# Two perceiver layers with cross-attention, windowed self-attention and expert feed-forwards

A Trainium2 kernel in Tile, and a series of changes to it. Each change is traced through the code, then its result is given.

The context arrives as NCH chunks of 512 positions, 49 in the input of the check; keys and values of the first `NPRE` = 9 chunks are made early with the seven products of `seven` and parked in the DRAM tiles `kv_d`, while those of the other chunks, `late`, are made during the cross-attention. That attention walks `sequence`, which mixes restored and late chunks; each chunk has four sub-blocks of two halves (`qp`), so halves 0 to 7 belong to chunk 0 and halves 8 to 15 to `late[0]`. After each half `fill` advances the products to `plan[n]`, a line laid above all points of `due`, and the values of a sub-block are read by `scaled` one sub-block later. Six PSUM banks come from the list `ring` through `take` and `give`, two more from tag `ac`, and `homes` tracks three key tiles, two of tag `kT` and one of tag `kTp`. Tile sets the semaphores and frees a slot after its tile's last access, and in the walk over `sequence` `queue <<` keeps the marked instructions of an engine in program order.

## The inputs

The reference program's inputs, by name, type and shape:

~~~text
x: float32 [1, 256, 512]
ctx_1024: float32 [1, 25088, 512]
L0_xattn_W: float32 [512, 1024]
L0_xattn_b: float32 [512]
L0_attn_Wqkv: float32 [1536, 512]
L0_attn_bqkv: float32 [1536]
L0_attn_Wo: float32 [512, 512]
L0_attn_bo: float32 [512]
L0_ffn_gate_w: float32 [16, 512]
L0_ffn_gate_bias: float32 [16]
L0_ffn_w1: float32 [16, 384, 512]
L0_ffn_w2: float32 [16, 512, 384]
L0_ffn_w3: float32 [16, 384, 512]
L0_ffn_ws1: float32 [384, 512]
L0_ffn_ws2: float32 [512, 384]
L0_ffn_ws3: float32 [384, 512]
L1_xattn_Wq: float32 [512, 512]
L1_xattn_bq: float32 [512]
L1_xattn_Wk: float32 [512, 512]
L1_xattn_bk: float32 [512]
L1_xattn_Wv: float32 [512, 512]
L1_xattn_bv: float32 [512]
L1_xattn_Wo: float32 [512, 512]
L1_xattn_bo: float32 [512]
L1_attn_w_qkv: float32 [512, 1536]
L1_attn_b_qkv: float32 [1536]
L1_attn_w_o: float32 [512, 512]
L1_attn_b_o: float32 [512]
L1_ffn_gate_w: float32 [512, 8]
L1_ffn_gate_b: float32 [8]
L1_ffn_w1: float32 [8, 512, 2048]
L1_ffn_b1: float32 [8, 2048]
L1_ffn_w2: float32 [8, 2048, 512]
L1_ffn_b2: float32 [8, 512]
L1_ffn_ln_g: float32 [512]
L1_ffn_ln_b: float32 [512]
~~~

## The kernel

This version passes the check below.

~~~python
import math
from contextlib import ExitStack
import concourse.bass as bass
import concourse.tile as tile
from concourse import mybir
from concourse.masks import make_identity
from concourse._compat import with_exitstack
F32 = mybir.dt.float32
AF = mybir.ActivationFunctionType
ALU = mybir.AluOpType
AX = mybir.AxisListType
PSUM = bass.MemoryType.PSUM
P = 128
D = 512
NT = 256
T = NT // P
DC = D // P
H = 16
HD = D // H
Q = H // 4
JC = 512
SUB = JC // P
NPRE = 9
LN_EPS = 1e-5
SCALE = 1.0 / math.sqrt(HD)
HB = D // 2
(R_L0X_B, R_L0A_BV, R_L0A_BO, R_L1X_BV, R_L1X_BO, R_L1A_BV, R_L1A_BO, R_LN_G, R_LN_B) = range(9)
C_L0A_BQ, C_L0A_BK, C_L1X_BQ, C_L1X_BK, C_L1A_BQ, C_L1A_BK = range(6)
NCOLS = 6
@with_exitstack
def perceiver_kernel(
    ctx: ExitStack,
    tc: tile.TileContext,
    x_d, ctx_d, rows_d, cols_d, gate_rows_d,
    l0x_w_d, l0a_wqkv_d, l0a_wo_d, l0g_w_d, l0e_d,
    l1x_w_d, l1a_wqkv_d, l1a_wo_d, l1g_w_d, l1e_d, l1b1_d, l1b2_d,
    out_d,
):
    nc = tc.nc
    NCH = ctx_d.shape[0]
    NE0 = l0e_d.shape[0] - 1
    I0 = 384
    IC0 = I0 // P
    NE1, NHF = l1e_d.shape[0], l1e_d.shape[1]
    FH = l1b1_d.shape[2] // NHF * P
    FC = FH // P
    const = ctx.enter_context(tc.tile_pool(name="const", bufs=1))
    work = ctx.enter_context(tc.tile_pool(name="work", bufs=2))
    small = ctx.enter_context(tc.tile_pool(name="small", bufs=4))
    psum = ctx.enter_context(tc.tile_pool(name="psum", bufs=2, space=PSUM))
    ring = [f"b{k}" for k in range(6)]
    def take(what, shape=None):
        home = ring.pop(0)
        return psum.tile(shape or [P, 512], F32, tag=home, name=f"ps_{what}", bufs=1), home
    def give(home):
        ring.append(home)
    def ps_mm(shape=None):
        tile, home = take("mm", shape)
        give(home)
        return tile
    ps_sc = ps_mm
    def ps_ac(shape=None):
        return psum.tile(shape or [P, 512], F32, tag="ac", name="ps_ac", bufs=2)
    ctx_scope = ExitStack()
    kvp = ctx_scope.enter_context(tc.tile_pool(name="kvp", bufs=3, side="right"))
    dram = ctx_scope.enter_context(
        tc.tile_pool(name="dram", bufs=1, space=bass.MemoryType.DRAM)
    )
    early_scope = ExitStack()
    early = early_scope.enter_context(tc.tile_pool(name="early", bufs=2, side="right"))
    l0_scope = ExitStack()
    l0 = l0_scope.enter_context(tc.tile_pool(name="l0", bufs=1))
    x = const.tile([P, T, D], F32, name="x")
    nc.sync.dma_start(out=x, in_=x_d.rearrange("(t p) d -> p t d", p=P))
    rows = {}
    def load_rows(pool, first, last):
        part = pool.tile([P, last + 1 - first, D], F32, name=f"rows{first}")
        nc.gpsimd.dma_start(out=part, in_=rows_d[first : last + 1].partition_broadcast(P))
        for k in range(first, last + 1):
            rows[k] = part[:, k - first, :]
    load_rows(kvp, R_L1X_BV, R_L1X_BO)
    grow = const.tile([P, NE0 + NE1], F32, name="grow")
    nc.gpsimd.dma_start(out=grow, in_=gate_rows_d.partition_broadcast(P))
    cols = const.tile([P, NCOLS, DC], F32, name="cols")
    nc.gpsimd.dma_start(out=cols, in_=cols_d)
    l0g_w = const.tile([P, DC, NE0], F32, name="l0g_w")
    nc.gpsimd.dma_start(out=l0g_w, in_=l0g_w_d)
    l1g_w = const.tile([P, DC, NE1], F32, name="l1g_w")
    nc.gpsimd.dma_start(out=l1g_w, in_=l1g_w_d)
    l1b1 = const.tile([P, NE1, NHF * FC], F32, name="l1b1")
    nc.gpsimd.dma_start(out=l1b1, in_=l1b1_d)
    ident = const.tile([P, P], F32, name="ident")
    make_identity(nc, ident)
    eps = const.tile([P, 1], F32, name="eps")
    nc.vector.memset(eps, LN_EPS)
    tri = const.tile([P, NE0, NE0], F32, name="tri")
    nc.gpsimd.memset(tri, 1.0)
    nc.gpsimd.affine_select(
        out=tri, in_=tri, compare_op=ALU.is_ge, fill=0.0, base=-1,
        pattern=[[1, NE0], [-1, NE0]], channel_multiplier=0,
    )
    band = const.tile([P, 2 * P], F32, name="band")
    nc.gpsimd.memset(band, 0.0)
    nc.gpsimd.affine_select(
        out=band, in_=band, compare_op=ALU.is_ge, fill=-1e30, base=-1,
        pattern=[[1, 2 * P]], channel_multiplier=-1,
    )
    nc.gpsimd.affine_select(
        out=band, in_=band, compare_op=ALU.is_ge, fill=-1e30, base=P,
        pattern=[[-1, 2 * P]], channel_multiplier=1,
    )
    halves = const.tile([P, P], F32, name="halves")
    nc.gpsimd.memset(halves, 0.0)
    nc.gpsimd.memset(halves[0:64, 64:128], -9e15)
    nc.gpsimd.memset(halves[64:128, 0:64], -9e15)
    class InOrder:
        def __lshift__(self, ins):
            tc.keep_in_program_order(ins)
    queue = InOrder()
    def norm_stats(src):
        st = small.tile([P, 6], F32, tag="bn_st", name="bn_st")
        nc.vector.bn_stats(out=st, in_=src)
        mv = small.tile([P, 2], F32, tag="bn_mv", name="bn_mv")
        nc.vector.bn_aggr(out=mv, in_=st)
        sd = small.tile([P, 1], F32, tag="bn_sd", name="bn_sd")
        nc.scalar.activation(sd, mv[:, 1:2], AF.Sqrt, bias=eps)
        rs = small.tile([P, 1], F32, tag="bn_rs", name="bn_rs")
        nc.vector.reciprocal(rs, sd)
        return mv[:, 0:1], rs
    def norm_T(roll=0, fill=None):
        xT = work.tile([P, DC, NT], F32, tag="xT", name="xT", bufs=1)
        for t in range(T):
            mean, rs = norm_stats(x[:, t, :])
            xn = work.tile([P, D], F32, tag="xn", name="xn")
            nc.vector.tensor_scalar(xn, x[:, t, :], mean, rs, ALU.subtract, ALU.mult)
            if t == 0 and fill:
                fill(2)
            tp = ps_mm([P, DC, P])
            for dc in range(DC):
                queue << nc.tensor.transpose(tp[:, dc, :], xn[:, dc * P : (dc + 1) * P], ident)
            at = (t * P - roll) % NT
            first = min(P, NT - at)
            nc.vector.tensor_copy(xT[:, :, at : at + first], tp[:, :, :first])
            if first < P:
                nc.vector.tensor_copy(xT[:, :, : P - first], tp[:, :, first:])
        return xT
    def add_rows(t, ps, row):
        tmp = work.tile([P, D], F32, tag="tmp", name="tmp")
        nc.vector.tensor_add(tmp, ps, rows[row])
        nc.vector.tensor_add(x[:, t, :], x[:, t, :], tmp)
    def feature_major(res, w, f0, xT, col, scale=None):
        for fc in range(DC):
            ps = ps_mm([P, NT])
            for dc in range(DC):
                queue << nc.tensor.matmul(
                    ps, w[:, dc, f0 + fc * P : f0 + (fc + 1) * P], xT[:, dc, :],
                    start=dc == 0, stop=dc == DC - 1,
                )
            b = cols[:, col, fc : fc + 1]
            if scale is None:
                nc.vector.tensor_scalar(res[:, fc, :], ps, b, None, ALU.add)
            else:
                nc.vector.tensor_scalar(res[:, fc, :], ps, b, scale, ALU.add, ALU.mult)
    def project_out(oT, w, row):
        for t in range(T):
            ps = ps_mm()
            for dc in range(DC):
                queue << nc.tensor.matmul(
                    ps, oT[:, dc, t * P : (t + 1) * P], w[:, dc, :],
                    start=dc == 0, stop=dc == DC - 1,
                )
            add_rows(t, ps, row)
    def self_attention(xT, wo, col_q, row_v, row_o, blocks, load_qkv, roll=0, fill=None):
        fill = fill or (lambda n: None)
        with tc.tile_pool(name="sa", bufs=1) as sa:
            v = sa.tile([P, T, D], F32, name="v_sa")
            oT = sa.tile([P, DC, NT], F32, name="oT")
            qT = sa.tile([P, DC, NT], F32, name="qT_sa")
            kT = sa.tile([P, DC, NT], F32, name="kT_sa")
            with tc.tile_pool(name="saw", bufs=1) as saw:
                wqkv = load_qkv(saw)
                xT = xT()
                feature_major(qT, wqkv, 0, xT, col_q)
                feature_major(kT, wqkv, D, xT, col_q + 1)
                for t in range(T):
                    ps = ps_mm()
                    for dc in range(DC):
                        queue << nc.tensor.matmul(
                            ps, xT[:, dc, t * P : (t + 1) * P], wqkv[:, dc, 2 * D : 3 * D],
                            start=dc == 0, stop=dc == DC - 1,
                        )
                    nc.vector.tensor_add(v[:, t, :], ps, rows[row_v])
            with tc.tile_pool(name="sas", bufs=2) as sas:
                attention_blocks(sas, qT, kT, v, oT, blocks, roll, fill)
            fill(1)
            project_out(oT, wo, row_o)
    def attention_blocks(sas, qT, kT, v, oT, blocks, roll, fill):
        def weights(t, qp):
            keys, mask = blocks[t]
            k0, nk = keys[0] * P, len(keys) * P
            mask_b = mask.unsqueeze(1).to_broadcast([P, 2, nk])
            sc = [ps_sc([P, 2, 256]) for _ in range(4)]
            for i in range(2):
                for r in range(4):
                    part = slice(32 * r, 32 * r + 32)
                    queue << nc.tensor.matmul(
                        sc[r][:, i, :nk],
                        qT[part, 2 * qp + i, t * P : (t + 1) * P],
                        kT[part, 2 * qp + i, k0 : k0 + nk],
                        start=True, stop=True,
                    )
            e = sas.tile([P, 4, 2, nk], F32, tag="e_sa", name="e_sa", padded_shape=[P, 4, 2, 256])
            nm = small.tile([P, 4, 2], F32, tag="nm_sa", name="nm_sa")
            sm = small.tile([P, 4, 2], F32, tag="sm_sa", name="sm_sa")
            for r in range(4):
                s = sas.tile([P, 2, nk], F32, tag="s_sa", name="s_sa", padded_shape=[P, 2, 256])
                nc.vector.scalar_tensor_tensor(
                    s, sc[r][:, :, :nk], SCALE, mask_b, ALU.mult, ALU.add
                )
                nc.vector.tensor_reduce(nm[:, r, :], s, AX.X, ALU.max, negate=True)
                for i in range(2):
                    nc.scalar.activation(
                        e[:, r, i, :], s[:, i, :], AF.Exp, bias=nm[:, r, i : i + 1],
                        accum_out=sm[:, r, i : i + 1],
                    )
            rc = small.tile([P, 4, 2], F32, tag="rc_sa", name="rc_sa")
            nc.vector.reciprocal(rc, sm)
            for r in range(4):
                nc.vector.tensor_mul(
                    e[:, r], e[:, r], rc[:, r].unsqueeze(2).to_broadcast([P, 2, nk])
                )
            return e
        def attend(t, qp, e):
            keys, _ = blocks[t]
            pT = sas.tile([P, 4, 2, 2, P], F32, tag="pT", name="pT", bufs=1)
            for r in range(4):
                tp = ps_ac([P, 2, 2, P])
                for i in range(2):
                    for kb in range(len(keys)):
                        queue << nc.tensor.transpose(tp[:, i, kb, :], e[:, r, i, kb * P : (kb + 1) * P], ident)
                nc.any.tensor_copy(pT[:, r, :, : len(keys), :], tp[:, :, : len(keys), :])
            av = ps_mm([P, 2, P])
            for i in range(2):
                for kb, kt in enumerate(keys):
                    for r in range(4):
                        h = 4 * (2 * qp + i) + r
                        queue << nc.tensor.matmul(
                            av[32 * r : 32 * r + 32, i, :],
                            v[:, kt, h * HD : (h + 1) * HD],
                            pT[:, r, i, kb, :],
                            start=kb == 0 and i == 0, stop=kb == len(keys) - 1,
                            skip_group_check=True,
                        )
            at = (t * P + roll) % NT
            first = min(P, NT - at)
            q2 = slice(2 * qp, 2 * qp + 2)
            nc.vector.tensor_copy(oT[:, q2, at : at + first], av[:, :, :first])
            if first < P:
                nc.vector.tensor_copy(oT[:, q2, : P - first], av[:, :, first:])
        pending = None
        for t in range(T):
            for qp in range(Q // 2):
                e = weights(t, qp)
                fill(2 if pending is None else 1)
                if pending is not None:
                    attend(*pending)
                pending = (t, qp, e)
        fill(1)
        attend(*pending)
    def top_k_mask(vals, n, k):
        other = vals.unsqueeze(1).to_broadcast([P, n, n])
        own = vals.unsqueeze(2).to_broadcast([P, n, n])
        gt = work.tile([P, n, n], F32, tag="tk_gt", name="tk_gt")
        nc.vector.tensor_tensor(gt, other, own, ALU.is_gt)
        eq = work.tile([P, n, n], F32, tag="tk_eq", name="tk_eq")
        nc.vector.tensor_tensor(eq, other, own, ALU.is_equal)
        nc.vector.tensor_mul(eq, eq, tri[:, :n, :n])
        nc.vector.tensor_add(gt, gt, eq)
        rank = small.tile([P, n], F32, tag="tk_rank", name="tk_rank")
        nc.vector.tensor_reduce(rank, gt, AX.X, ALU.add)
        mask = small.tile([P, n], F32, tag="tk_mask", name="tk_mask")
        nc.vector.tensor_scalar(mask, rank, float(k), None, ALU.is_lt)
        return mask
    def gate_logits(xT, t, w, n):
        ps = ps_mm([P, n])
        for dc in range(DC):
            queue << nc.tensor.matmul(
                ps, xT[:, dc, t * P : (t + 1) * P], w[:, dc, :],
                start=dc == 0, stop=dc == DC - 1,
            )
        return ps
    def quarter(t, i, j):
        return t[:, 2 * i : 2 * i + 2, HB * j : HB * (j + 1)]
    wq7 = kvp.tile([P, 2, 7, 2, HB], F32, name="wq7", bufs=1)
    W_A11, W_A12, W_A22, W_S1, W_S2, W_S3, W_S4 = range(7)
    def load_weights(k, matrix):
        for j, part in ((0, W_A11), (1, W_A12)):
            nc.sync.dma_start(out=wq7[:, k, part], in_=l1x_w_d[:, matrix, 2 * j : 2 * j + 2, :HB])
        a21 = early.tile([P, 2, HB], F32, tag="a21", name="a21")
        nc.sync.dma_start(out=a21, in_=l1x_w_d[:, matrix, 0:2, HB:])
        nc.sync.dma_start(out=wq7[:, k, W_A22], in_=l1x_w_d[:, matrix, 2:4, HB:])
        w = wq7[:, k]
        nc.vector.tensor_add(w[:, W_S1], a21, w[:, W_A22])
        nc.vector.tensor_sub(w[:, W_S2], w[:, W_S1], w[:, W_A11])
        nc.vector.tensor_sub(w[:, W_S3], w[:, W_A11], a21)
        nc.vector.tensor_sub(w[:, W_S4], w[:, W_A12], w[:, W_S2])
    def key_bias(i):
        return cols[:, C_L1X_BK, 2 * i : 2 * i + 2].unsqueeze(2).to_broadcast([P, 2, HB])
    def value_bias(i):
        return rows[R_L1X_BV][:, HB * i : HB * (i + 1)].unsqueeze(1).to_broadcast([P, 2, HB])
    dbk = kvp.tile([P, 2], F32, name="dbk", bufs=1)
    nc.vector.tensor_sub(dbk, cols[:, C_L1X_BK, 2:4], cols[:, C_L1X_BK, 0:2])
    dbv = kvp.tile([P, HB], F32, name="dbv", bufs=1)
    nc.vector.tensor_sub(dbv, rows[R_L1X_BV][:, HB:], rows[R_L1X_BV][:, :HB])
    def chunk_sums(ct):
        ts = kvp.tile([P, 4, 2, HB], F32, tag="ts", name="ts", bufs=2)
        def steps():
            b11, b12, b21, b22 = (quarter(ct, i, j) for i in range(2) for j in range(2))
            for k, (a, b) in enumerate(((b12, b11), (b22, ts[:, 0]), (b22, b12), (ts[:, 1], b21))):
                queue << nc.gpsimd.tensor_sub(ts[:, k], a, b)
                yield
        return ts, steps()
    def seven(ct, ts, out, is_key):
        w = wq7[:, 0 if is_key else 1]
        def times(a, b):
            ps, home = take("kv", [P, 2, HB])
            fixed, moving = (w[:, a], b) if is_key else (b, w[:, a])
            for m in range(2):
                for d in range(2):
                    queue << nc.tensor.matmul(
                        ps[:, m, :], fixed[:, d, m * P : (m + 1) * P], moving[:, d, :],
                        start=d == 0, stop=d == 1,
                    )
            return ps, home
        def c(i, j):
            return quarter(out, i, j) if is_key else quarter(out, j, i)
        bias, more = (key_bias(0), dbk.unsqueeze(2)) if is_key else (value_bias(0), dbv.unsqueeze(1))
        c11, c12, c21, c22 = c(0, 0), c(0, 1), c(1, 0), c(1, 1)
        for a, b, uses in (
            (W_A11, quarter(ct, 0, 0), ((c11, bias),)),
            (W_S2, ts[:, 1], ((c12, c11),)),
            (W_A12, quarter(ct, 1, 0), ((c11, c11),)),
            (W_S3, ts[:, 2], ((c21, c21),)),
            (W_S1, ts[:, 0], ((c22, c21), (c12, c12))),
            (W_S4, quarter(ct, 1, 1), ((c12, c12),)),
            (W_A22, ts[:, 3], ((c21, c21),)),
        ):
            ps, home = times(a, b)
            for to, old in uses:
                queue << nc.vector.tensor_tensor(
                    to, old, ps, ALU.subtract if a == W_A22 else ALU.add
                )
            if a == W_S2:
                queue << nc.gpsimd.tensor_add(c21, c12, more.to_broadcast([P, 2, HB]))
            give(home)
            yield
    csum = const.tile([P, DC, NCH], F32, name="csum")
    kv_d = [dram.tile([2, P, DC * JC], F32, name=f"kv{c}") for c in range(NPRE)]
    summed = set()
    def chunk_sum(c, ct):
        if c in summed:
            return
        summed.add(c)
        if c % 3 == 0:
            nc.vector.tensor_reduce(csum[:, :, c], ct, AX.X, ALU.add)
        else:
            for dc in range(DC):
                junk = early.tile([P, JC], F32, tag="junk", name="junk")
                nc.scalar.activation(junk, ct[:, dc, :], AF.Identity, accum_out=csum[:, dc, c : c + 1])
    def load_sum(c):
        ct = kvp.tile([P, DC, JC], F32, tag="ct", name="ct")
        nc.sync.dma_start(out=ct, in_=ctx_d[c])
        chunk_sum(c, ct)
    def early_load(c):
        if c < FIRST:
            ct = early.tile([P, DC, JC], F32, tag="ck", name="ck")
        else:
            ct = kvp.tile([P, DC, JC], F32, tag="ct", name="ct")
        nc.sync.dma_start(out=ct, in_=ctx_d[c])
        chunk_sum(c, ct)
        ts, steps = chunk_sums(ct)
        for _ in steps:
            pass
        return ct, ts
    def early_chunk(c, ct, ts):
        kT = kvp.tile([P, DC, JC], F32, tag="kT", name="kT", bufs=2)
        yield from seven(ct, ts, kT, True)
        nc.gpsimd.dma_start(out=kv_d[c][0], in_=kT.rearrange("p c j -> p (c j)"))
        v = kvp.tile([P, SUB, D], F32, tag="v", name="v", bufs=2)
        yield from seven(ct, ts, v, False)
        nc.gpsimd.dma_start(out=kv_d[c][1], in_=v.rearrange("p s d -> p (s d)"))
    FIRST = 7
    load_weights(0, 1)
    first = [early_load(0)]
    load_weights(1, 2)
    load_rows(l0, R_L0X_B, R_L0A_BO)
    first.append(early_load(1))
    rest = list(range(FIRST, NCH))
    for c in range(FIRST):
        units = early_chunk(c, *first[c])
        n = min(8, len(rest)) if c + 1 < FIRST else len(rest)
        for k in range(14):
            for c2 in rest[n * k // 14 : n * (k + 1) // 14]:
                load_sum(c2)
            next(units, 0)
        for _ in units:
            pass
        rest = rest[n:]
        if c + 2 < FIRST:
            first.append(early_load(c + 2))
    early_scope.close()
    def early_rest():
        for c in range(FIRST, NPRE):
            yield from early_chunk(c, *early_load(c))
    unmade = early_rest()
    def early_fill(n):
        for _ in range(2 * n):
            next(unmade, 0)
    l0a_scope = ExitStack()
    l0w = l0a_scope.enter_context(tc.tile_pool(name="l0w", bufs=1))
    l0a_wo = l0w.tile([P, DC, D], F32, name="l0a_wo")
    with tc.tile_pool(name="l0xw", bufs=1) as l0xw:
        l0x_w = l0xw.tile([P, 2 * DC, D], F32, name="l0x_w")
        nc.sync.dma_start(out=l0x_w, in_=l0x_w_d)
        nc.sync.dma_start(out=l0a_wo, in_=l0a_wo_d)
        cmean = const.tile([P, DC], F32, name="cmean")
        nc.vector.tensor_reduce(cmean, csum, AX.X, ALU.add)
        nc.vector.tensor_scalar(cmean, cmean, 1.0 / (NCH * JC), None, ALU.mult)
        cmean_b = l0xw.tile([P, DC, P], F32, name="cmean_b")
        nc.vector.tensor_copy(cmean_b, cmean.unsqueeze(2).to_broadcast([P, DC, P]))
        xT = norm_T()
        pss = [ps_mm() for _ in range(T)]
        for k in range(2 * DC):
            for t in range(T):
                lhsT = xT[:, k, t * P : (t + 1) * P] if k < DC else cmean_b[:, k - DC, :]
                queue << nc.tensor.matmul(pss[t], lhsT, l0x_w[:, k, :], start=k == 0, stop=k == 2 * DC - 1)
        for t in range(T):
            add_rows(t, pss[t], R_L0X_B)
    def l0a_qkv(pool):
        w = pool.tile([P, DC, 3 * D], F32, name="l0a_wqkv")
        nc.sync.dma_start(out=w, in_=l0a_wqkv_d)
        return w
    self_attention(
        lambda: norm_T(fill=early_fill), l0a_wo, C_L0A_BQ, R_L0A_BV, R_L0A_BO,
        [([0], band[:, P:]), ([0, 1], band)], l0a_qkv, fill=early_fill,
    )
    l0a_scope.close()
    l0_scope.close()
    moe_scope = ExitStack()
    moe0 = moe_scope.enter_context(tc.tile_pool(name="moe0", bufs=2))
    xT = norm_T(fill=early_fill)
    early_fill(NPRE * 7)
    comb = []
    for t in range(T):
        ps = gate_logits(xT, t, l0g_w, NE0)
        score = small.tile([P, NE0], F32, tag="score", name="score")
        nc.scalar.activation(score, ps, AF.Sigmoid)
        sb = small.tile([P, NE0], F32, tag="sb", name="sb")
        nc.vector.tensor_add(sb, score, grow[:, :NE0])
        g = sb.rearrange("p (g e) -> p g e", g=4)
        pair = small.tile([P, 4, 6], F32, tag="pair", name="pair")
        nc.vector.tensor_add(pair[:, :, 0:3], g[:, :, 0:3], g[:, :, 1:4])
        nc.vector.tensor_add(pair[:, :, 3:5], g[:, :, 0:2], g[:, :, 2:4])
        nc.vector.tensor_add(pair[:, :, 5:6], g[:, :, 0:1], g[:, :, 3:4])
        gs = small.tile([P, 4], F32, tag="gs", name="gs")
        nc.vector.tensor_reduce(gs, pair, AX.X, ALU.max)
        gm = top_k_mask(gs, 4, 2)
        low = small.tile([P, 4], F32, tag="low", name="low")
        nc.vector.tensor_scalar(low, gm, 1.0, 1e30, ALU.subtract, ALU.mult)
        m = small.tile([P, NE0], F32, tag="msk", name="msk")
        m3 = m.rearrange("p (g e) -> p g e", g=4)
        nc.vector.tensor_mul(m3, g, gm.unsqueeze(2).to_broadcast([P, 4, 4]))
        nc.vector.tensor_add(m3, m3, low.unsqueeze(2).to_broadcast([P, 4, 4]))
        sel = top_k_mask(m, NE0, 4)
        w = small.tile([P, NE0], F32, tag="w0", name="w0")
        nc.vector.tensor_mul(w, score, sel)
        den = small.tile([P, 1], F32, tag="den", name="den")
        nc.vector.tensor_reduce(den, w, AX.X, ALU.add)
        nc.vector.tensor_scalar(den, den, 1e-20, None, ALU.add)
        nc.vector.reciprocal(den, den)
        cb = const.tile([P, NE0], F32, name=f"comb{t}")
        nc.vector.tensor_scalar(cb, w, den, 2.5, ALU.mult, ALU.mult)
        comb.append(cb)
    def moe0_out(e, hT, wt):
        w2 = wt[:, 2 * DC * I0 :].rearrange("p (i h) -> p i h", h=D)
        for t in range(T):
            ps = ps_ac()
            for ic in range(IC0):
                queue << nc.tensor.matmul(
                    ps, hT[:, ic, t * P : (t + 1) * P], w2[:, ic, :],
                    start=ic == 0, stop=ic == IC0 - 1,
                )
            if e < NE0:
                nc.vector.scalar_tensor_tensor(
                    x[:, t, :], ps, comb[t][:, e : e + 1], x[:, t, :], ALU.mult, ALU.add
                )
            else:
                nc.vector.tensor_add(x[:, t, :], x[:, t, :], ps)
    pending = None
    for e in range(NE0 + 1):
        wt = moe0.tile([P, 2 * DC * I0 + IC0 * D], F32, tag="we0", name="we0", bufs=3)
        nc.sync.dma_start(out=wt, in_=l0e_d[e])
        w1 = wt[:, : DC * I0].rearrange("p (c i) -> p c i", c=DC)
        w3 = wt[:, DC * I0 : 2 * DC * I0].rearrange("p (c i) -> p c i", c=DC)
        hT = moe0.tile([P, IC0, NT], F32, tag="hT0", name="hT0")
        for ic in range(IC0):
            gu = ps_sc([P, 2, NT])
            for k, wk in enumerate((w1, w3)):
                for dc in range(DC):
                    queue << nc.tensor.matmul(
                        gu[:, k, :], wk[:, dc, ic * P : (ic + 1) * P], xT[:, dc, :],
                        start=dc == 0, stop=dc == DC - 1,
                    )
            sg = moe0.tile([P, NT], F32, tag="sg", name="sg")
            nc.scalar.activation(sg, gu[:, 0, :], AF.Silu)
            nc.vector.tensor_mul(hT[:, ic, :], sg, gu[:, 1, :])
        if pending is not None:
            moe0_out(*pending)
        pending = (e, hT, wt)
    moe0_out(*pending)
    moe_scope.close()
    with tc.tile_pool(name="xa", bufs=2) as xa:
        e_like = xa.tile([P, H // 2, NT], F32, tag="e", name="wq", bufs=4)
        wq = e_like.rearrange("p a b -> p (a b)").rearrange("p (c d) -> p c d", c=DC)
        nc.sync.dma_start(out=wq, in_=l1x_w_d[:, 0])
        late = list(range(NPRE, NCH))
        sequence, n = [], 0
        for k in range(NCH):
            if n * NCH <= k * NPRE and n < NPRE:
                sequence.append(n)
                n += 1
            else:
                sequence.append(late[k - n])
        cts, kTs, vs_of = {}, {}, {}
        homes = {("kT", k): None for k in range(2)} | {("kTp", 0): None}
        def key_tile(c):
            home = next(h for h in homes if homes[h] is None)
            homes[home] = c
            if home[0] == "kT":
                kTs[c] = kvp.tile([P, DC, JC], F32, tag="kT", name="kT", bufs=2)
            else:
                kTs[c] = xa.tile([P, DC, JC], F32, tag="kTp", name="kTp", bufs=1)
        def finished(c):
            homes[next(h for h in homes if homes[h] == c)] = None
        made = set()
        def load(k):
            if k < len(late):
                cts[k] = kvp.tile([P, DC, JC], F32, tag="ct", name="ct")
                nc.sync.dma_start(out=cts[k], in_=ctx_d[late[k]])
        def projections():
            load(0)
            load(1)
            ts, steps = chunk_sums(cts[0])
            for _ in steps:
                pass
            for k, c in enumerate(late):
                if k == 0:
                    key_tile(c)
                    for n, step in enumerate(seven(cts[k], ts, kTs[c], True)):
                        if n == 6:
                            made.add(("k", c))
                        yield step
                load(k + 2)
                if k + 1 < len(late):
                    next_ts, steps = chunk_sums(cts[k + 1])
                v = kvp.tile([P, SUB, D], F32, tag="v", name="v", bufs=2)
                for s in range(SUB):
                    vs_of[c, s] = v[:, s, :]
                for n, step in enumerate(seven(cts[k], ts, v, False)):
                    next(steps, 0)
                    if n == 6:
                        made.add(("v", c))
                    yield step
                if k + 1 < len(late):
                    ts, c = next_ts, late[k + 1]
                    key_tile(c)
                    for n, step in enumerate(seven(cts[k + 1], ts, kTs[c], True)):
                        if n == 6:
                            made.add(("k", c))
                        yield step
        stream = projections()
        total, done = 14 * len(late), 0
        def fill(upto):
            nonlocal done
            while done < upto and next(stream, 0) is None:
                done += 1
        fill(7)
        qT = xa.tile([P, DC, NT], F32, name="qT", bufs=1)
        feature_major(qT, wq, 0, norm_T(), C_L1X_BQ, SCALE)
        acc = [ps_ac([P, 2, NT]) for _ in range(2)]
        def restore(c):
            key_tile(c)
            nc.sync.dma_start(out=kTs[c].rearrange("p c j -> p (c j)"), in_=kv_d[c][0])
            vp = xa.tile([P, SUB, D], F32, tag="vp", name="vp", bufs=1)
            nc.sync.dma_start(out=vp.rearrange("p s d -> p (s d)"), in_=kv_d[c][1])
            for s in range(SUB):
                vs_of[c, s] = vp[:, s, :]
        def scores(c, s, qp, e, nm, sm, first):
            sc, homes_of = zip(*(take("sc", [P, 2, NT]) for _ in range(4)))
            for i in range(2):
                for r in range(4):
                    part = slice(32 * r, 32 * r + 32)
                    queue << nc.tensor.matmul(
                        sc[r][:, i, :],
                        kTs[c][part, 2 * qp + i, s * P : (s + 1) * P],
                        qT[part, 2 * qp + i, :],
                        start=True, stop=True,
                    )
            first()
            for r in range(4):
                queue << nc.vector.tensor_reduce(
                    nm[:, 2 * qp : 2 * qp + 2, r], sc[r], AX.X, ALU.max, negate=True
                )
                for i in range(2):
                    q = 2 * qp + i
                    queue << nc.scalar.activation(
                        e[:, 4 * i + r, :], sc[r][:, i, :], AF.Exp,
                        bias=nm[:, q, r : r + 1], accum_out=sm[:, q, r : r + 1],
                    )
                if r < 2:
                    give(homes_of[r])
            return homes_of[2:]
        def attend(first, last, qp, es, v):
            for i in range(2):
                for r in range(4):
                    h = 4 * (2 * qp + i) + r
                    queue << nc.tensor.matmul(
                        acc[qp][32 * r : 32 * r + 32, i, :],
                        v[:, h * HD : (h + 1) * HD], es[qp][:, 4 * i + r, :],
                        start=first and i == 0, stop=last, skip_group_check=True,
                    )
        def inverse(sm):
            rc = small.tile([P, H], F32, tag="rc", name="rc")
            queue << nc.vector.reciprocal(rc, sm.rearrange("p q r -> p (q r)"))
            return rc
        def scaled(c, s, rc):
            vs = xa.tile([P, D], F32, tag="vs", name="vs", bufs=3)
            queue << nc.gpsimd.tensor_mul(
                vs.rearrange("p (h d) -> p h d", h=H),
                vs_of[c, s].rearrange("p (h d) -> p h d", h=H),
                rc.unsqueeze(2).to_broadcast([P, H, HD]),
            )
            return vs
        halves_of = NCH * SUB * 2
        due = [(0, done), (halves_of, total)]
        for at, c in enumerate(sequence):
            if c >= NPRE:
                k = 14 * (c - NPRE)
                due += [(2 * SUB * at, k + 7), (2 * SUB * at + 2, k + 14)]
        plan, at = [done], due[0]
        while at[0] < halves_of:
            slope, to = max(((d[1] - at[1]) / (d[0] - at[0]), d) for d in due if d[0] > at[0])
            plan += [math.ceil(at[1] + slope * k) for k in range(1, to[0] - at[0] + 1)]
            at = to
        pending, n = None, 0
        restore(sequence[0])
        for c, following in zip(sequence, [*sequence[1:], None]):
            for s in range(SUB):
                if s == SUB - 1 and following is not None and following < NPRE:
                    restore(following)
                assert c < NPRE or ("k", c) in made
                nm = small.tile([P, Q, 4], F32, tag="nm", name="nm")
                sm = small.tile([P, Q, 4], F32, tag="sm", name="sm")
                es = []
                for qp in range(2):
                    e = xa.tile([P, H // 2, NT], F32, tag="e", name="e", bufs=4)
                    es.append(e)
                    def first():
                        if qp == 0 and pending is not None:
                            pc, ps, psm = pending[2]
                            pending[1][1] = scaled(pc, ps, inverse(psm))
                    last = scores(c, s, qp, e, nm, sm, first)
                    n += 1
                    fill(min(plan[n], done + 1))
                    give(last[0])
                    fill(plan[n])
                    give(last[1])
                    assert qp == 0 or c < NPRE or ("v", c) in made
                    if pending is not None:
                        attend(*pending[0], qp, *pending[1])
                pending = ((n == 2, n == halves_of), [es, None], [c, s, sm])
            finished(c)
        pc, ps, psm = pending[2]
        pending[1][1] = scaled(pc, ps, inverse(psm))
        for qp in range(2):
            attend(*pending[0], qp, *pending[1])
        wo = kvp.tile([P, DC, JC], F32, tag="ct", name="wo")
        nc.sync.dma_start(out=wo, in_=l1x_w_d[:, 3])
        oT = xa.tile([P, DC, NT], F32, tag="oT", name="oT", bufs=1)
        for qp in range(2):
            queue << nc.vector.tensor_copy(oT[:, 2 * qp : 2 * qp + 2, :], acc[qp])
        project_out(oT, wo, R_L1X_BO)
    ctx_scope.close()
    late_pool = ctx.enter_context(tc.tile_pool(name="late", bufs=1))
    load_rows(late_pool, R_L1A_BV, R_LN_B)
    l1b2 = late_pool.tile([NE1, D], F32, name="l1b2")
    nc.gpsimd.dma_start(out=l1b2, in_=l1b2_d)
    ffn_scope = ExitStack()
    ffn = ffn_scope.enter_context(tc.tile_pool(name="ffn", bufs=2, side="right"))
    with tc.tile_pool(name="l1a", bufs=1) as l1a:
        l1a_wo = l1a.tile([P, DC, D], F32, name="l1a_wo")
        nc.sync.dma_start(out=l1a_wo, in_=l1a_wo_d)
        def l1a_qkv(pool):
            w = pool.tile([P, DC, 3 * D], F32, name="l1a_wqkv")
            nc.sync.dma_start(out=w, in_=l1a_wqkv_d)
            return w
        self_attention(
            lambda: norm_T(roll=64), l1a_wo, C_L1A_BQ, R_L1A_BV, R_L1A_BO,
            [([0], halves), ([1], halves)], l1a_qkv, roll=64,
        )
    xT = norm_T()
    probs = []
    y = late_pool.tile([P, T, D], F32, name="y")
    for t in range(T):
        ps = gate_logits(xT, t, l1g_w, NE1)
        lg = small.tile([P, NE1], F32, tag="lg", name="lg")
        nc.vector.tensor_add(lg, ps, grow[:, NE0:])
        nc.vector.tensor_scalar(lg, lg, 1.0 / 0.9, None, ALU.mult)
        keep = top_k_mask(lg, NE1, 2)
        nm = small.tile([P, 1], F32, tag="nm1", name="nm1")
        nc.vector.tensor_reduce(nm, lg, AX.X, ALU.max, negate=True)
        ex = small.tile([P, NE1], F32, tag="ex", name="ex")
        nc.scalar.activation(ex, lg, AF.Exp, bias=nm)
        nc.vector.tensor_mul(ex, ex, keep)
        sm = small.tile([P, 1], F32, tag="sm1", name="sm1")
        nc.vector.tensor_reduce(sm, ex, AX.X, ALU.add)
        nc.vector.reciprocal(sm, sm)
        pr = const.tile([P, NE1], F32, name=f"probs{t}")
        nc.vector.tensor_scalar(pr, ex, sm, None, ALU.mult)
        probs.append(pr)
        tp = ps_mm([NE1, P])
        queue << nc.tensor.transpose(tp, pr, ident)
        prT = small.tile([NE1, P], F32, tag="prT", name="prT")
        nc.vector.tensor_copy(prT, tp)
        ps = ps_mm()
        queue << nc.tensor.matmul(ps, prT, l1b2, start=True, stop=True)
        nc.vector.tensor_copy(y[:, t, :], ps)
    def ffn_out(e, hT, wt):
        w2 = wt[:, DC * FH :].rearrange("p (f h) -> p f h", h=D)
        for t in range(T):
            ps = ps_ac()
            for fc in range(FC):
                queue << nc.tensor.matmul(
                    ps, hT[:, fc, t * P : (t + 1) * P], w2[:, fc, :],
                    start=fc == 0, stop=fc == FC - 1,
                )
            nc.vector.scalar_tensor_tensor(
                y[:, t, :], ps, probs[t][:, e : e + 1], y[:, t, :], ALU.mult, ALU.add
            )
    pending = None
    for e in range(NE1):
        for hf in range(NHF):
            wt = ffn.tile([P, DC * FH + FC * D], F32, tag="we1", name="we1", bufs=4)
            nc.sync.dma_start(out=wt, in_=l1e_d[e, hf])
            w1 = wt[:, : DC * FH].rearrange("p (c f) -> p c f", c=DC)
            hT = ffn.tile([P, FC, NT], F32, tag="hT1", name="hT1")
            for fc in range(FC):
                ps = ps_sc([P, NT])
                for dc in range(DC):
                    queue << nc.tensor.matmul(
                        ps, w1[:, dc, fc * P : (fc + 1) * P], xT[:, dc, :],
                        start=dc == 0, stop=dc == DC - 1,
                    )
                b = hf * FC + fc
                nc.scalar.activation(hT[:, fc, :], ps, AF.Gelu, bias=l1b1[:, e, b : b + 1])
            if pending is not None:
                ffn_out(*pending)
            pending = (e, hT, wt)
    ffn_out(*pending)
    ffn_scope.close()
    out_v = out_d.rearrange("(t p) d -> p t d", p=P)
    for t in range(T):
        mean, rs = norm_stats(y[:, t, :])
        yn = work.tile([P, D], F32, tag="xn", name="yn")
        nc.vector.tensor_scalar(yn, y[:, t, :], mean, rs, ALU.subtract, ALU.mult)
        nc.vector.tensor_mul(yn, yn, rows[R_LN_G])
        add_rows(t, yn, R_LN_B)
        nc.sync.dma_start(out=out_v[:, t, :], in_=x[:, t, :])
def _by_partition(w):
    k, n = w.shape
    return w.reshape(k // P, P, n).transpose(1, 0, 2)
def _layout(i):
    import numpy as np
    a = {}
    a["x"] = i["x"].reshape(NT, D)
    a["ctx"] = i["ctx_1024"].reshape(-1, JC, DC, P).transpose(0, 3, 2, 1)
    wqkv1 = i["L1_attn_w_qkv"].reshape(D, H, 3, HD).transpose(0, 2, 1, 3).reshape(D, 3 * D)
    bqkv1 = i["L1_attn_b_qkv"].reshape(H, 3, HD).transpose(1, 0, 2).reshape(3 * D)
    bqkv0 = i["L0_attn_bqkv"]
    a["rows"] = np.stack([
        i["L0_xattn_b"], bqkv0[2 * D :], i["L0_attn_bo"], i["L1_xattn_bv"], i["L1_xattn_bo"],
        bqkv1[2 * D :], i["L1_attn_b_o"], i["L1_ffn_ln_g"], i["L1_ffn_ln_b"],
    ])
    a["cols"] = np.stack([
        bqkv0[:D], bqkv0[D : 2 * D], i["L1_xattn_bq"], i["L1_xattn_bk"], bqkv1[:D], bqkv1[D : 2 * D],
    ]).reshape(NCOLS, DC, P).transpose(2, 0, 1)
    a["gate_rows"] = np.concatenate([i["L0_ffn_gate_bias"], i["L1_ffn_gate_b"]])
    a["l0x_w"] = _by_partition(i["L0_xattn_W"].T)
    a["l0a_wqkv"] = _by_partition(i["L0_attn_Wqkv"].T)
    a["l0a_wo"] = _by_partition(i["L0_attn_Wo"].T)
    a["l0g_w"] = _by_partition(i["L0_ffn_gate_w"].T)
    def packed(parts):
        return np.concatenate([_by_partition(w).reshape(P, -1) for w in parts], axis=1)
    experts = list(zip(i["L0_ffn_w1"], i["L0_ffn_w3"], i["L0_ffn_w2"]))
    experts.append((i["L0_ffn_ws1"], i["L0_ffn_ws3"], i["L0_ffn_ws2"]))
    a["l0e"] = np.stack([packed([w.T for w in e]) for e in experts])
    a["l1x_w"] = np.stack([_by_partition(i[f"L1_xattn_{w}"]) for w in ("Wq", "Wk", "Wv", "Wo")], axis=1)
    a["l1a_wqkv"] = _by_partition(wqkv1)
    a["l1a_wo"] = _by_partition(i["L1_attn_w_o"])
    a["l1g_w"] = _by_partition(i["L1_ffn_gate_w"])
    w1, w2 = i["L1_ffn_w1"], i["L1_ffn_w2"]
    fh = 512
    a["l1e"] = np.stack([
        np.stack([
            packed([w1[e][:, f : f + fh], w2[e][f : f + fh]]) for f in range(0, w1.shape[2], fh)
        ])
        for e in range(w1.shape[0])
    ])
    ne, f = i["L1_ffn_b1"].shape
    a["l1b1"] = i["L1_ffn_b1"].reshape(ne, f // P, P).transpose(2, 0, 1)
    a["l1b2"] = i["L1_ffn_b2"]
    return {k: np.ascontiguousarray(v) for k, v in a.items()}
def kernel(**inputs):
    import numpy as _np
    import concourse.bacc as _bacc
    import concourse.tile as _tile
    from concourse import mybir as _mybir
    from concourse.bass_utils import run_bass_kernel_spmd as _run
    nc = _bacc.Bacc("TRN2", target_bir_lowering=False, num_devices=1)
    arrays, args = {}, []
    for name, a in _layout({k: _np.asarray(v) for k, v in inputs.items()}).items():
        arrays[f"in_{name}_dram"] = a
        args.append(nc.dram_tensor(f"in_{name}_dram", a.shape, _mybir.dt.from_np(a.dtype), kind="ExternalInput").ap())
    args.append(nc.dram_tensor("out_0_dram", (NT, D), F32, kind="ExternalOutput").ap())
    with _tile.TileContext(nc) as tc:
        perceiver_kernel(tc, *args)
    r = _run(nc, [arrays], core_ids=[0])
    return r.results[0]["out_0_dram"].reshape(1, NT, D)
~~~

## The check

Each version is built for the chip and then run in the instruction-level simulator with its race detector on. The run must end, and the outputs must be finite and agree with the reference within bounds. A version can fail by a data race (a PSUM bank conflict among them), a semaphore race, a deadlock, NaN or inf, wrong values, a read of memory that it has not written, or a refusal by the build. The simulator fills memory that was never written with NaN and refuses most reads of bytes that still belong to an earlier tile. Tile gives a tile its slot at its first write; tiles of one tag take their slots in the order in which the code first writes them, while other ready work may be reordered; a deadlock over slots is found when the kernel is built.

## Change 1, to the kernel above

~~~diff
--- before.py
+++ after.py
@@ -384,11 +384,21 @@
         return ct, ts
     def early_chunk(c, ct, ts):
         kT = kvp.tile([P, DC, JC], F32, tag="kT", name="kT", bufs=2)
-        yield from seven(ct, ts, kT, True)
-        nc.gpsimd.dma_start(out=kv_d[c][0], in_=kT.rearrange("p c j -> p (c j)"))
-        v = kvp.tile([P, SUB, D], F32, tag="v", name="v", bufs=2)
-        yield from seven(ct, ts, v, False)
-        nc.gpsimd.dma_start(out=kv_d[c][1], in_=v.rearrange("p s d -> p (s d)"))
+        for part in range(2):
+            if part == 0:
+                out = kvp.tile([P, DC, JC], F32, tag="kT", name="kT", bufs=2)
+            else:
+                out = kvp.tile([P, SUB, D], F32, tag="v", name="v", bufs=2)
+            for n, step in enumerate(seven(ct, ts, out, part == 0)):
+                if n == 3:
+                    store()
+                yield step
+            unstored.append((kv_d[c][part], out.rearrange("p a b -> p (a b)")))
+    unstored = []
+    def store():
+        for to, out in unstored:
+            nc.gpsimd.dma_start(out=to, in_=out)
+        unstored.clear()
     FIRST = 7
     load_weights(0, 1)
     first = [early_load(0)]
~~~

The gpsimd stores of each finished kT or v tile to kv_d are collected in unstored and issued by store() partway through the next seven, instead of directly after their own. Two things are to be checked: whether every entry of unstored is issued before restore reads its half of kv_d, and whether each tile awaiting its store keeps its slot in the two-buffer kT and v tags.

`early_chunk` appends one entry after each `seven`, so nine chunks make 18 entries. The only call of `store()` stands under `if n == 3:` in that same loop. The kT entry of chunk c is issued during the v products of c, and the v entry of c during the kT products of c+1. `early_fill(NPRE * 7)` makes 126 calls of `next(unmade, 0)` for the 28 steps of chunks 7 and 8, so the generator ends with a last append, `kv_d[8][1]`. That entry stays in `unstored`: 17 of 18 are issued.

The slots hold. Each store is issued before the next tile but one of its tag is first written, and Tile frees a slot only after all accesses of its tile. The `kT` made above the loop is never written and takes no slot.

`sequence` contains chunk 8, and `restore(8)` loads `kv_d[8][1]` into `vp`. Those 128 × 2048 elements were never written, so they are NaN.

Verdict: it produces NaN or inf.

Result: the version produced NaN or inf.

~~~text
NonfiniteError: kv8_128 has 262144 nan elements, 100%
~~~

## Change 2, to the kernel above

~~~diff
--- before.py
+++ after.py
@@ -384,11 +384,21 @@
         return ct, ts
     def early_chunk(c, ct, ts):
         kT = kvp.tile([P, DC, JC], F32, tag="kT", name="kT", bufs=2)
-        yield from seven(ct, ts, kT, True)
-        nc.gpsimd.dma_start(out=kv_d[c][0], in_=kT.rearrange("p c j -> p (c j)"))
-        v = kvp.tile([P, SUB, D], F32, tag="v", name="v", bufs=2)
-        yield from seven(ct, ts, v, False)
-        nc.gpsimd.dma_start(out=kv_d[c][1], in_=v.rearrange("p s d -> p (s d)"))
+        for part in range(2):
+            if part == 0:
+                out = kvp.tile([P, DC, JC], F32, tag="kT", name="kT", bufs=2)
+            else:
+                out = kvp.tile([P, SUB, D], F32, tag="v", name="v", bufs=2)
+            for n, step in enumerate(seven(ct, ts, out, part == 0)):
+                if n == 3:
+                    store()
+                yield step
+            unstored.append((kv_d[c][part], out.rearrange("p a b -> p (a b)")))
+    unstored = []
+    def store():
+        for to, out in unstored:
+            queue << nc.gpsimd.dma_start(out=to, in_=out)
+        unstored.clear()
     FIRST = 7
     load_weights(0, 1)
     first = [early_load(0)]
@@ -450,6 +460,7 @@
     moe0 = moe_scope.enter_context(tc.tile_pool(name="moe0", bufs=2))
     xT = norm_T(fill=early_fill)
     early_fill(NPRE * 7)
+    store()
     comb = []
     for t in range(T):
         ps = gate_logits(xT, t, l0g_w, NE0)
@@ -579,14 +590,18 @@
                             made.add(("k", c))
                         yield step
         stream = projections()
-        total, done = 14 * len(late), 0
+        groups, done = (1, 2, 1, 2, 1), 0
+        total = 2 * len(groups) * len(late)
         def fill(upto):
             nonlocal done
-            while done < upto and next(stream, 0) is None:
+            while done < min(upto, total):
+                for _ in range(groups[done % len(groups)]):
+                    next(stream)
                 done += 1
-        fill(7)
+        fill(5)
         qT = xa.tile([P, DC, NT], F32, name="qT", bufs=1)
         feature_major(qT, wq, 0, norm_T(), C_L1X_BQ, SCALE)
+        fill(11)
         acc = [ps_ac([P, 2, NT]) for _ in range(2)]
         def restore(c):
             key_tile(c)
@@ -595,7 +610,7 @@
             nc.sync.dma_start(out=vp.rearrange("p s d -> p (s d)"), in_=kv_d[c][1])
             for s in range(SUB):
                 vs_of[c, s] = vp[:, s, :]
-        def scores(c, s, qp, e, nm, sm, first):
+        def scores(c, s, qp, e, nm, sm, first, between):
             sc, homes_of = zip(*(take("sc", [P, 2, NT]) for _ in range(4)))
             for i in range(2):
                 for r in range(4):
@@ -608,6 +623,8 @@
                     )
             first()
             for r in range(4):
+                if r == 3:
+                    between()
                 queue << nc.vector.tensor_reduce(
                     nm[:, 2 * qp : 2 * qp + 2, r], sc[r], AX.X, ALU.max, negate=True
                 )
@@ -645,8 +662,8 @@
         due = [(0, done), (halves_of, total)]
         for at, c in enumerate(sequence):
             if c >= NPRE:
-                k = 14 * (c - NPRE)
-                due += [(2 * SUB * at, k + 7), (2 * SUB * at + 2, k + 14)]
+                k = 2 * len(groups) * (c - NPRE)
+                due += [(2 * SUB * at, k + len(groups)), (2 * SUB * at + 2, k + 2 * len(groups))]
         plan, at = [done], due[0]
         while at[0] < halves_of:
             slope, to = max(((d[1] - at[1]) / (d[0] - at[0]), d) for d in due if d[0] > at[0])
@@ -669,7 +686,10 @@
                         if qp == 0 and pending is not None:
                             pc, ps, psm = pending[2]
                             pending[1][1] = scaled(pc, ps, inverse(psm))
-                    last = scores(c, s, qp, e, nm, sm, first)
+                    def between():
+                        if done < plan[n + 1] and groups[done % len(groups)] == 1:
+                            fill(done + 1)
+                    last = scores(c, s, qp, e, nm, sm, first, between)
                     n += 1
                     fill(min(plan[n], done + 1))
                     give(last[0])
~~~

The kv_d stores are deferred through a queued store() with a final flush, and fill now advances seven in groups, reaching eleven after feature_major and sometimes running inside scores through between. Two things are to be checked: whether key_tile finds a free entry in homes each time fill or restore calls it, and whether the queued gpsimd stores and grouped products leave every engine an order that can complete.

`fill(5)` gives `late[0]` the entry ("kT", 0), the eleventh group gives `late[1]` ("kT", 1), and `restore(sequence[0])` takes ("kTp", 0). The next `key_tile` comes with group 20, counted from 0. From (0, 11) the steepest `due` point is (306, 320), so `plan[8]` is 20 and `plan[9]` is 21. Half 8 places `late[2]`, after `finished(c)` freed chunk 0's entry.

The stores read tiles already written and wait for nothing later. The values of `late[2]` begin with group 25; `plan[13]` is 25 and `plan[14]` is 26, so `between` of half 13 issues it. Its queued Vector `tensor_tensor` first writes a third `v` tile, while both slots hold the values of `late[0]` and `late[1]`.

The slot of `late[0]` is freed after `scaled` has read s = 2 and s = 3, in `first()` of halves 14 and 16. Each needs the queued `nc.vector.reciprocal`, which stands behind that `tensor_tensor`. The add waits for the slot, the slot for the multiply, the multiply for the reciprocal, the reciprocal for the add. The product's bank, handed on as half 14's fourth score bank, stops TensorE as well.

Verdict: it deadlocks.

Result: the version deadlocked.

~~~text
DeadlockException: Deadlock detected!
Tile ct_4126 (needed by I-4127, InstDMACopy from kernel.py::560) is waiting for a slot of tag 'ct' (without tag= or offset=, a tile's tag is its name) of pool 'kvp' (bufs=3); all of that tag's slots are held by ct_2996, ct_3212, ct_3669.
Tile vp_6990 (needed by I-6991, InstDMACopy from kernel.py::610) is waiting for a slot of tag 'vp' (without tag= or offset=, a tile's tag is its name) of pool 'xa' (bufs=1); all of that tag's slots are held by vp_5158.
Tile v_3672 (needed by I-3678, InstTensorTensor from kernel.py::350) is waiting for a slot of tag 'v' (without tag= or offset=, a tile's tag is its name) of pool 'kvp' (bufs=2); all of that tag's slots are held by v_2999, v_3215.
[cut]
~~~

## Change 3, to the kernel above

~~~diff
--- before.py
+++ after.py
@@ -384,11 +384,21 @@
         return ct, ts
     def early_chunk(c, ct, ts):
         kT = kvp.tile([P, DC, JC], F32, tag="kT", name="kT", bufs=2)
-        yield from seven(ct, ts, kT, True)
-        nc.gpsimd.dma_start(out=kv_d[c][0], in_=kT.rearrange("p c j -> p (c j)"))
-        v = kvp.tile([P, SUB, D], F32, tag="v", name="v", bufs=2)
-        yield from seven(ct, ts, v, False)
-        nc.gpsimd.dma_start(out=kv_d[c][1], in_=v.rearrange("p s d -> p (s d)"))
+        for part in range(2):
+            if part == 0:
+                out = kvp.tile([P, DC, JC], F32, tag="kT", name="kT", bufs=2)
+            else:
+                out = kvp.tile([P, SUB, D], F32, tag="v", name="v", bufs=2)
+            for n, step in enumerate(seven(ct, ts, out, part == 0)):
+                if n == 3:
+                    store()
+                yield step
+            unstored.append((kv_d[c][part], out.rearrange("p a b -> p (a b)")))
+    unstored = []
+    def store():
+        for to, out in unstored:
+            queue << nc.gpsimd.dma_start(out=to, in_=out)
+        unstored.clear()
     FIRST = 7
     load_weights(0, 1)
     first = [early_load(0)]
@@ -450,6 +460,7 @@
     moe0 = moe_scope.enter_context(tc.tile_pool(name="moe0", bufs=2))
     xT = norm_T(fill=early_fill)
     early_fill(NPRE * 7)
+    store()
     comb = []
     for t in range(T):
         ps = gate_logits(xT, t, l0g_w, NE0)
@@ -579,14 +590,17 @@
                             made.add(("k", c))
                         yield step
         stream = projections()
-        total, done = 14 * len(late), 0
+        groups, done = (1, 2, 1, 2, 1), 0
+        total = 2 * len(groups) * len(late)
         def fill(upto):
             nonlocal done
-            while done < upto and next(stream, 0) is None:
+            while done < min(upto, total):
+                for _ in range(groups[done % len(groups)]):
+                    next(stream)
                 done += 1
-        fill(7)
+        fill(5)
         qT = xa.tile([P, DC, NT], F32, name="qT", bufs=1)
-        feature_major(qT, wq, 0, norm_T(), C_L1X_BQ, SCALE)
+        feature_major(qT, wq, 0, norm_T(fill=lambda n: fill(8)), C_L1X_BQ, SCALE)
         acc = [ps_ac([P, 2, NT]) for _ in range(2)]
         def restore(c):
             key_tile(c)
@@ -595,7 +609,7 @@
             nc.sync.dma_start(out=vp.rearrange("p s d -> p (s d)"), in_=kv_d[c][1])
             for s in range(SUB):
                 vs_of[c, s] = vp[:, s, :]
-        def scores(c, s, qp, e, nm, sm, first):
+        def scores(c, s, qp, e, nm, sm, first, between):
             sc, homes_of = zip(*(take("sc", [P, 2, NT]) for _ in range(4)))
             for i in range(2):
                 for r in range(4):
@@ -608,6 +622,8 @@
                     )
             first()
             for r in range(4):
+                if r == 3:
+                    between()
                 queue << nc.vector.tensor_reduce(
                     nm[:, 2 * qp : 2 * qp + 2, r], sc[r], AX.X, ALU.max, negate=True
                 )
@@ -645,8 +661,8 @@
         due = [(0, done), (halves_of, total)]
         for at, c in enumerate(sequence):
             if c >= NPRE:
-                k = 14 * (c - NPRE)
-                due += [(2 * SUB * at, k + 7), (2 * SUB * at + 2, k + 14)]
+                k = 2 * len(groups) * (c - NPRE)
+                due += [(2 * SUB * at, k + len(groups)), (2 * SUB * at + 2, k + 2 * len(groups))]
         plan, at = [done], due[0]
         while at[0] < halves_of:
             slope, to = max(((d[1] - at[1]) / (d[0] - at[0]), d) for d in due if d[0] > at[0])
@@ -669,7 +685,10 @@
                         if qp == 0 and pending is not None:
                             pc, ps, psm = pending[2]
                             pending[1][1] = scaled(pc, ps, inverse(psm))
-                    last = scores(c, s, qp, e, nm, sm, first)
+                    def between():
+                        if done < plan[n + 1] and groups[done % len(groups)] == 1:
+                            fill(done + 1)
+                    last = scores(c, s, qp, e, nm, sm, first, between)
                     n += 1
                     fill(min(plan[n], done + 1))
                     give(last[0])
~~~

The kv_d stores go through a deferred, queued store(), and fill advances seven in groups, running inside norm_T up to eight and inside scores through between. Two things are to be checked: whether the PSUM homes that ring hands out in norm_T and between can be freed under the queued order, and whether store() has issued every kv_d half before restore reads it.

`fill(8)` in `norm_T` runs groups 5 to 7, four products of the values of `late[0]`, before `tp = ps_mm([P, DC, P])`. `seven` calls `give(home)` after issuing the Vector reads of the bank, so a later taker waits only on instructions already in the queues. In `between`, four banks went to scores and two came back, so `ring` holds four. Its product follows the eight score matmuls on TensorE, which need no reduction of this half.

The Vector add also needs a `v` slot. From (0, 8) the steepest `due` point is (306, 320); `plan[16]` is 25 and `plan[17]` is 26. The third late value tile, group 25, begins in half 16, after `first()` there issued the last `scaled` read of `late[0]`. Later values keep this order: those of `late[j]` start with group 10j + 5, and even the closest, `late[11]` in half 104, follow the `first()` that issued the last read of `late[j - 2]`. Each such wait points backwards too, and the banks are freed.

`early_chunk` makes 18 entries. `early_fill(NPRE * 7)` exhausts the 28 steps of chunks 7 and 8, so the last append is done, and `store()` on the next line issues it. Every `restore` is traced later, and Tile orders its read of the `kv_d` tile after the store.

Verdict: it passes the check.

Result: the version passed the check.

## Change 4, on top of change 3

~~~diff
--- before.py
+++ after.py
@@ -397,7 +397,7 @@
     unstored = []
     def store():
         for to, out in unstored:
-            queue << nc.gpsimd.dma_start(out=to, in_=out)
+            nc.gpsimd.dma_start(out=to, in_=out)
         unstored.clear()
     FIRST = 7
     load_weights(0, 1)
@@ -600,7 +600,8 @@
                 done += 1
         fill(5)
         qT = xa.tile([P, DC, NT], F32, name="qT", bufs=1)
-        feature_major(qT, wq, 0, norm_T(fill=lambda n: fill(8)), C_L1X_BQ, SCALE)
+        feature_major(qT, wq, 0, norm_T(fill=lambda n: fill(10)), C_L1X_BQ, SCALE)
+        fill(11)
         acc = [ps_ac([P, 2, NT]) for _ in range(2)]
         def restore(c):
             key_tile(c)
~~~

The stores in store() are no longer kept in program order, the fill inside norm_T runs to ten groups, and fill(11) follows feature_major. Two things are to be checked: whether homes has a free entry for every key_tile call once the second late chunk's keys are begun before restore(sequence[0]), and whether unordered stores still read kT and v before their slots are reused.

`fill(5)` puts the keys of `late[0]` in ("kT", 0), and `fill(11)` those of `late[1]` in ("kT", 1); `restore(sequence[0])` finds ("kTp", 0). From (0, 11) the steepest `due` point is (306, 320), giving `plan[8]` = 20 and `plan[9]` = 21. The keys of `late[2]`, group 20, therefore start in half 8, when `finished(c)` has emptied chunk 0's entry.

Each unordered store is still an access of its kT or v tile, and Tile releases the slot after all accesses. The stores depend only on products issued before them.

The break is in tag `v`, `bufs=2`. `plan[13]` is 25 and `plan[14]` is 26, so `between` of half 13 starts the values of `late[2]`. The first `nc.vector.tensor_tensor` needs a slot; the values of `late[0]` and `late[1]` hold both. `scaled` must still read `late[0]` for s = 2 and s = 3, in halves 14 and 16, after a `nc.vector.reciprocal` that `queue` keeps behind this very `tensor_tensor`. Slot, gpsimd multiply, reciprocal and add wait in a circle. The product's bank, also the fourth score bank of half 14, stays occupied.

Verdict: it deadlocks.

Result: the version deadlocked.

~~~text
DeadlockException: Deadlock detected!
Tile ct_4126 (needed by I-4127, InstDMACopy from kernel.py::560) is waiting for a slot of tag 'ct' (without tag= or offset=, a tile's tag is its name) of pool 'kvp' (bufs=3); all of that tag's slots are held by ct_2950, ct_3212, ct_3669.
Tile vp_6990 (needed by I-6991, InstDMACopy from kernel.py::610) is waiting for a slot of tag 'vp' (without tag= or offset=, a tile's tag is its name) of pool 'xa' (bufs=1); all of that tag's slots are held by vp_5158.
Tile v_3672 (needed by I-3678, InstTensorTensor from kernel.py::350) is waiting for a slot of tag 'v' (without tag= or offset=, a tile's tag is its name) of pool 'kvp' (bufs=2); all of that tag's slots are held by v_2953, v_3215.
[cut]
~~~

## Change 5, on top of change 3

~~~diff
--- before.py
+++ after.py
@@ -622,8 +622,6 @@
                     )
             first()
             for r in range(4):
-                if r == 3:
-                    between()
                 queue << nc.vector.tensor_reduce(
                     nm[:, 2 * qp : 2 * qp + 2, r], sc[r], AX.X, ALU.max, negate=True
                 )
~~~

The call of between() inside scores is removed, so projection groups are issued only by the fill calls that follow scores. Two things are to be checked: whether those calls still reach plan[n], so that the keys and values of c are in made when asserted, and whether the homes that ring then hands to seven can be freed under the queued order of the engines.

After each `scores`, `fill(min(plan[n], done + 1))` and `fill(plan[n])` run, so `done` equals `plan[n]` at the end of every half. `plan` lies on or above each `due` point: a late chunk at position `at` has its five key groups by half 8·at and its five value groups two halves later. `made` gets its entry in the seventh step, inside the fifth group. The key assert comes at n = 8·at, and the value assert first at n = 8·at + 2, so both find it.

When `scores` returns, `ring` holds four banks: two left over and two given back at `if r < 2:`. The reads of the tile that last held each bank were issued before, so a product's TensorE wait points to earlier instructions. `seven` gives its bank after its own Vector reads.

Those reads write v, whose tag has two slots. From (0, 8) the slope is 312/306; `plan[16]` is 25 and `plan[17]` is 26. Group 25, the third late value tile, follows `scores` of half 16, whose `first()` issued the last read of `late[0]`. The slot is freed without any later instruction. Later values of `late[j]`, from group 10j + 5, also follow the last read of `late[j - 2]`; the closest, `late[11]`, does so in half 104.

Verdict: it passes the check.

Result: the version passed the check.

## Change 6, on top of change 3

~~~diff
--- before.py
+++ after.py
@@ -397,7 +397,7 @@
     unstored = []
     def store():
         for to, out in unstored:
-            queue << nc.gpsimd.dma_start(out=to, in_=out)
+            nc.gpsimd.dma_start(out=to, in_=out)
         unstored.clear()
     FIRST = 7
     load_weights(0, 1)
~~~

The deferred gpsimd stores in store() are no longer passed to queue, so the scheduler may move them relative to other gpsimd work. Two things are to be checked: whether each kT and v slot can still be released for the tile that next needs it without a cycle of waits, and whether restore's loads from kv_d remain ordered after the stores.

Within `early_chunk`, the store of kT of chunk c is issued in the fourth step of its v products, and the store of v in the fourth step of the next kT products, for chunk 8 in the flush. Both precede the next tile but one of their tag. For its data a store waits only for writes of its own tile, issued before it, and `queue` puts it behind no other instruction.

In the cross-attention `done` starts at 8 and the slope is 312/306, so `plan[16]` is 25 and `plan[17]` is 26. The third late v tile, group 25, is begun by `between` in half 16. The queued reciprocal and multiply of the last `scaled` of `late[0]` come from `first()`, earlier in that half. Later values follow the last read of the values two late chunks before, the closest in half 104 for `late[11]`, and `finished` frees a key entry after its last scores are issued. Each wait for a slot points backwards, so there is no circle.

`early_fill(NPRE * 7)` exhausts the generator, and the `store()` after it issues the last of 18 stores before any `restore` is traced. The Trainium skill, "DMA: Bandwidth & Descriptors", requires a wait on the first DMA's completion semaphore when a second reads its bytes. Both access the same `kv_d` tile, so Tile sets that wait however the stores are moved.

Verdict: it passes the check.

Result: the version passed the check.

## Change 7, on top of change 3

~~~diff
--- before.py
+++ after.py
@@ -600,7 +600,8 @@
                 done += 1
         fill(5)
         qT = xa.tile([P, DC, NT], F32, name="qT", bufs=1)
-        feature_major(qT, wq, 0, norm_T(fill=lambda n: fill(8)), C_L1X_BQ, SCALE)
+        feature_major(qT, wq, 0, norm_T(fill=lambda n: fill(min(10,10))), C_L1X_BQ, SCALE)
+        fill(10)
         acc = [ps_ac([P, 2, NT]) for _ in range(2)]
         def restore(c):
             key_tile(c)
~~~

The fill run inside norm_T goes to ten groups instead of eight, and a fill(10) is added after feature_major. Two things are to be checked: whether the PSUM homes and the v, ct and ts slots used by the two further groups can be obtained before norm_T's transposes in the queued order, and whether the plan built from done equal to ten leaves homes an entry for each key_tile call.

Groups 5 to 9, issued in `norm_T` before its transposes, are the seven value products of `late[0]`. They use one `v` tile, three `ct` tiles and two `ts` tiles, for tags of 2, 3 and 2 slots. The early chunks' products and stores, all issued before, free these slots. Each bank is given back after its Vector reads, so the transposes get theirs.

With `done` at 10, `late[0]` has ("kT", 0), chunk 0 takes ("kT", 1), and `late[1]` takes ("kTp", 0) in half 0. The slope is 310/306, so `plan[9]` is 20 and `plan[10]` is 21: `late[2]` needs an entry in half 9, after chunk 0 was finished.

`plan[14]` is 25 and `plan[15]` is 26, so `between` of half 14 begins the values of `late[2]`. Their first queued Vector `tensor_tensor` needs a third `v` slot; `late[0]` and `late[1]` hold both. `scaled` reads `late[0]` at s = 3 in half 16, through a queued `nc.vector.reciprocal` behind that `tensor_tensor`. Add, slot, multiply and reciprocal wait in a circle. The product's bank is half 15's fourth score bank, so TensorE halts too.

Verdict: it deadlocks.

Result: the version deadlocked.

~~~text
DeadlockException: Deadlock detected!
Tile ct_4165 (needed by I-4166, InstDMACopy from kernel.py::560) is waiting for a slot of tag 'ct' (without tag= or offset=, a tile's tag is its name) of pool 'kvp' (bufs=3); all of that tag's slots are held by ct_2950, ct_3251, ct_3708.
Tile vp_6990 (needed by I-6991, InstDMACopy from kernel.py::610) is waiting for a slot of tag 'vp' (without tag= or offset=, a tile's tag is its name) of pool 'xa' (bufs=1); all of that tag's slots are held by vp_5151.
Tile v_3711 (needed by I-3717, InstTensorTensor from kernel.py::350) is waiting for a slot of tag 'v' (without tag= or offset=, a tile's tag is its name) of pool 'kvp' (bufs=2); all of that tag's slots are held by v_2953, v_3254.
[cut]
~~~
